# A change to a kernel

A Trainium2 kernel in Tile for eight cores. Each change is traced through the code before it is run; then its result is given, and at the end why.

## The inputs

From the reference program:

~~~python
kernel_name = 'mk_prb_d1_jaxref_r8_ab6775'
_drawn_inputs = setup_float32
def setup_float32(seed: int=0):
    np.random.seed(seed)
    _w = jnp.asarray
    def _L0_attn_setup():
        import jax, jax.numpy as jnp
        import numpy as np
        NUM_HEADS = 16
        PAD_ID = 0.0
        key = jax.random.key(0)
        ks = jax.random.split(key, 9)
        B, T, C = (2, 256, 128)
        x = jax.random.normal(ks[0], (B, T, C), dtype=jnp.float32)
        lim = (6.0 / (C + C)) ** 0.5
        def w(k):
            return jax.random.uniform(k, (C, C), dtype=jnp.float32, minval=-lim, maxval=lim)
        def b(k):
            return jax.random.uniform(k, (C,), dtype=jnp.float32)
        return {'x': x, 'wq_w': w(ks[1]), 'wq_b': b(ks[2]), 'wk_w': w(ks[3]), 'wk_b': b(ks[4]), 'wv_w': w(ks[5]), 'wv_b': b(ks[6]), 'wo_w': w(ks[7]), 'wo_b': b(ks[8])}
    _L0_attn_in = _L0_attn_setup()
    def _L0_ffn_setup():
        import jax, jax.numpy as jnp
        import numpy as np
        N_EXP = 8
        TOP_K = 2
        CAPACITY_FACTOR = 1.25
        key = jax.random.key(0)
        ks = jax.random.split(key, 5)
        B, T, D = (4, 128, 128)
        H = 4 * D
        E = N_EXP
        x = jax.random.normal(ks[0], (B, T, D), jnp.float32)
        gate_w = jax.random.normal(ks[1], (D, E), jnp.float32) * 0.02
        c_fc = jax.random.normal(ks[2], (E, D, H), jnp.float32) * 0.02
        fc_bias = jnp.zeros((E, 1, H), jnp.float32)
        c_proj = jax.random.normal(ks[3], (E, H, D), jnp.float32) * 0.02
        proj_bias = jnp.zeros((E, 1, D), jnp.float32)
        return dict(x=x, gate_w=gate_w, c_fc=c_fc, fc_bias=fc_bias, c_proj=c_proj, proj_bias=proj_bias)
    _L0_ffn_in = _L0_ffn_setup()
    _d = {'L0_attn_x': _L0_attn_in['x'], 'L0_attn_wq_w': _L0_attn_in['wq_w'], 'L0_attn_wq_b': _L0_attn_in['wq_b'], 'L0_attn_wk_w': _L0_attn_in['wk_w'], 'L0_attn_wk_b': _L0_attn_in['wk_b'], 'L0_attn_wv_w': _L0_attn_in['wv_w'], 'L0_attn_wv_b': _L0_attn_in['wv_b'], 'L0_attn_wo_w': _L0_attn_in['wo_w'], 'L0_attn_wo_b': _L0_attn_in['wo_b'], 'L0_ffn_gate_w': _L0_ffn_in['gate_w'], 'L0_ffn_c_fc': _L0_ffn_in['c_fc'], 'L0_ffn_fc_bias': _L0_ffn_in['fc_bias'], 'L0_ffn_c_proj': _L0_ffn_in['c_proj'], 'L0_ffn_proj_bias': _L0_ffn_in['proj_bias']}
    _x0 = _d['L0_attn_x']
    _d['L0_attn_x'] = jax.random.normal(jax.random.fold_in(jax.random.key(0), 1), (8, 512, 128), dtype=_x0.dtype)
    del _x0
    return _d
def setup_float32(seed=0):
    import zlib
    import numpy as np
    out = dict(_drawn_inputs(seed))
    spreads = {'L0_ffn_fc_bias': (0.0, 0.625), 'L0_ffn_proj_bias': (0.0, 0.1)}
    factors = {'L0_attn_wk_b': 8.0}
    for name, (base, spread) in spreads.items():
        noise = np.random.default_rng([zlib.crc32(name.encode()), seed]).standard_normal(out[name].shape)
        drawn = base * np.exp(spread * noise) if base else spread * noise
        out[name] = jnp.asarray(drawn.astype(out[name].dtype))
    for name, factor in factors.items():
        out[name] = (out[name] * factor).astype(out[name].dtype)
    return out
def setup_inputs():
    return {k: jnp.asarray(v).astype(jnp.bfloat16) for k, v in setup_float32(0).items()}
~~~

## The kernel

This version passes the check below.

~~~python
from contextlib import ExitStack
import numpy as np
import concourse.bass as bass
import concourse.tile as tile
from concourse import mybir
from concourse.libnrt import (
    PhysicalAddress,
    get_dma_mask_from_physical,
    logical_to_physical_core_id,
)
F32 = mybir.dt.float32
BF = mybir.dt.bfloat16
U32 = mybir.dt.uint32
ALU = mybir.AluOpType
ACTF = mybir.ActivationFunctionType
AX = mybir.AxisListType
ET = mybir.EngineType
GROUPS = [list(range(8))]
ALL = ("core_a", "core_b", "hbm")
C0 = 192
HC = C0 // 2
NS = 8 * C0
def input_shard_spec():
    return {"L0_attn_x": (ALL, None, None)}
def b3(ap, shape, pat, **kw):
    return ap.rearrange(pat, **kw).to_broadcast(shape)
def kernel(tc, ins, outs):
    nc = tc.nc
    x = ins["L0_attn_x"]
    out = outs[0]
    CAP = 1280.0
    SCALE = 8 ** -0.5
    V_ = nc.vector
    G_ = nc.gpsimd
    A_ = nc.scalar
    T_ = nc.tensor
    lt = np.zeros((8, 8), np.float32)
    for p in range(8):
        lt[p, :p] = 1.0
    lt_dram = nc.inline_tensor(lt, name="lt_tab")
    xgd = nc.dram_tensor("xgd", [NS + 1024, 128], BF)
    yd = nc.dram_tensor("yd", [NS, 128], BF)
    with (
        tc.sbuf_pool(name="const", bufs=1) as cp,
        tc.sbuf_pool(name="work", bufs=1) as wp,
        tc.sbuf_pool(name="pp", bufs=4) as pp,
        tc.psum_pool(name="psS", bufs=2) as psS,
        tc.psum_pool(name="psV", bufs=2) as psV,
        tc.psum_pool(name="psM", bufs=2) as psM,
        tc.manual_schedule(),
        ExitStack() as stack,
    ):
        Y = wp.tile([HC, 16, 128], BF, name="Y")
        Yg = wp.tile([128, 2, 4, 128], BF, name="Yg")
        xgT = wp.tile([128, 16, HC], BF, name="xgT")
        fin = [wp.tile([128, 256], BF, name=f"fin{h}") for h in range(2)]
        acc = wp.tile([128, 4, 128], F32, name="acc")
        NG = 18
        units = [("x", n) for n in range(NG)] + [("g", e) for e in range(8)] + [("x", n) for n in range(NG, 32)]
        live = {}
        pvs = {}
        def pre_unit(u):
            if u >= len(units):
                return
            kind, n = units[u]
            S = psS.tile([128, 4, 256], F32, name="S", tag="S")
            live[u] = [S, None]
            if kind == "x":
                j, g, kt = n // 8, n % 8 // 4, n % 4
                for i in range(2):
                    q = QH[j][g][:, 4 * i:4 * i + 4, :]
                    T_.matmul(S[:, 2 * i:2 * i + 2, :].rearrange("p a b -> p (a b)"),
                              lhsT=kT[g][:, 128 * kt:128 * (kt + 1)], rhs=q, start=True, stop=True)
            else:
                for t in range(4):
                    T_.matmul(S[:, t, 0:C0], lhsT=W1[:, n, t:512:4], rhs=xgT[:, 2 * n:2 * n + 2, :],
                              start=True, stop=True)
        def act_unit(u):
            kind, n = units[u]
            S = live[u][0]
            if kind == "x":
                P = pp.tile([128, 8, 128], BF, name="P", tag="P")
                A_.activation(P[:].rearrange("p h q -> p (h q)"), S[:].rearrange("p a b -> p (a b)"), ACTF.Exp, scale=SCALE)
            else:
                P = pp.tile([128, 4, C0], BF, name="H", tag="H")
                A_.activation(P[:], S[:, :, 0:C0], ACTF.Gelu)
            live[u][1] = P
        def post_unit(u):
            kind, n = units[u]
            P = live.pop(u)[1]
            if kind == "x":
                j, g, kt = n // 8, n % 8 // 4, n % 4
                if n % 8 == 0:
                    pvs[j] = psV.tile([128, 16, 9], F32, name="pv", tag="pv")
                for i in range(8):
                    h = 8 * g + i
                    T_.matmul(pvs[j][:, h, :], lhsT=P[:, i, :], rhs=V[:, kt, h, :],
                              start=(n % 8 == 0 and i == 0), stop=(kt == 3), skip_group_check=True)
            else:
                if n % 2 == 0:
                    pvs["y"] = psM.tile([HC, 4, 128], F32, name="y", tag="m")
                y = pvs["y"]
                for hf in range(2):
                    for t in range(4):
                        T_.matmul(y[:, 2 * (n % 2) + hf, :], lhsT=P[:, t, HC * hf:HC * (hf + 1)], rhs=W2[:, n, t, :],
                                  start=(t == 0), stop=(t == 3))
                if n % 2 == 1:
                    e2 = n // 2
                    V_.tensor_tensor(Y[:, 4 * e2:4 * e2 + 4, :].rearrange("p (e f) d -> p e f d", f=2),
                                     y[:].rearrange("p (e f) d -> p e f d", f=2),
                                     b3(pb[:, 2 * e2:2 * e2 + 2, :], [HC, 2, 2, 128], "p e (o d) -> p e o d", o=1), op=ALU.add)
                    nc.sync.dma_start(out=yd[4 * HC * e2:4 * HC * (e2 + 1), :].rearrange("(c p) d -> p c d", p=HC),
                                      in_=Y[:, 4 * e2:4 * e2 + 4, :])
        ot = {}
        def fin1(j):
            pv = pvs[j]
            rec = wp.tile([128, 16], F32, name=f"rec{j}")
            V_.reciprocal(rec[:], pv[:, :, 8])
            o = wp.tile([128, 16, 8], BF, name=f"o{j}")
            V_.tensor_tensor(o[:], pv[:, :, 0:8], b3(rec[:], [128, 16, 8], "p (h o) -> p h o", o=1), op=ALU.mult)
            ot[j] = o
        def fin2(j):
            pso = psM.tile([128, 128], BF, name="pso", tag="m")
            T_.transpose(pso[:], ot[j][:].rearrange("p h d -> p (h d)"), ident[:])
            oT = wp.tile([128, 128], BF, name=f"oT{j}")
            V_.tensor_scalar(oT[:], pso[:], colsT[:, 1:2], None, op0=ALU.add)
            ot[j] = oT
        def fin3(j, last):
            psa = psM.tile([128, 128], F32, name="psa", tag="m")
            T_.matmul(psa[:], lhsT=ot[j][:], rhs=WT[:, 3, :], start=True, stop=True)
            o_ = fin[j // 2][:, 128 * (j % 2):128 * (j % 2 + 1)] if last else acc[:, j, :]
            V_.tensor_tensor(o_, acc[:, j, :], psa[:], op=ALU.add)
        eps = cp.tile([128, 1], F32, name="eps")
        V_.memset(eps[:], 1e-5)
        ones = cp.tile([128, 128], BF, name="ones")
        V_.memset(ones[:], 1.0)
        scr = cp.tile([128, 1], F32, name="scr")
        A_.activation(scr[:], eps[:], ACTF.Exp)
        kT = [wp.tile([128, 512], BF, name=f"kT{s}") for s in range(2)]
        V_.memset(kT[0][64:128, :], 1.0)
        V_.memset(kT[1][0:64, :], 1.0)
        ones1 = cp.tile([1, 128], F32, name="ones1")
        V_.memset(ones1[:], 1.0)
        ident = cp.tile([128, 128], BF, name="ident")
        G_.memset(ident[:], 0.0)
        G_.affine_select(out=ident[:], in_=ident[:], compare_op=ALU.not_equal, fill=1.0, base=0,
                         pattern=[[-1, 128]], channel_multiplier=1)
        hm = cp.tile([128, 16], F32, name="hm")
        G_.memset(hm[:], 1.0)
        G_.affine_select(out=hm[:], in_=hm[:], compare_op=ALU.is_ge, fill=0.0, base=0,
                         pattern=[[-8, 16]], channel_multiplier=1)
        G_.affine_select(out=hm[:], in_=hm[:], compare_op=ALU.is_ge, fill=0.0, base=7,
                         pattern=[[8, 16]], channel_multiplier=-1)
        hx = [cp.tile([128, 8, 128], BF, name=f"hx{g}") for g in range(2)]
        for g in range(2):
            G_.tensor_copy(hx[g][:], b3(hm[:, 8 * g:8 * g + 8], [128, 8, 128], "p (h o) -> p h o", o=1))
        X = cp.tile([128, 4, 128], BF, name="X")
        nc.sync.dma_start(out=X[:], in_=x[:, :, :].rearrange("a (p j) c -> p (a j) c", j=4))
        W4 = [cp.tile([128, 128], BF, name=f"W4{i}") for i in range(4)]
        colb = cp.tile([128, 2], BF, name="colb")
        gw = cp.tile([128, 8], BF, name="gw")
        nc.sync.dma_start(out=W4[0][:], in_=ins["L0_attn_wq_w"][:, :])
        nc.sync.dma_start(out=W4[1][:], in_=ins["L0_attn_wk_w"][:, :])
        nc.sync.dma_start(out=colb[:, 0:1], in_=ins["L0_attn_wq_b"][:].rearrange("(c o) -> c o", o=1))
        nc.sync.dma_start(out=W4[2][:], in_=ins["L0_attn_wv_w"][:, :])
        nc.sync.dma_start(out=gw[:], in_=ins["L0_ffn_gate_w"][:, :])
        nc.sync.dma_start(out=W4[3][:], in_=ins["L0_attn_wo_w"][:, :])
        nc.sync.dma_start(out=colb[:, 1:2], in_=ins["L0_attn_wv_b"][:].rearrange("(c o) -> c o", o=1))
        W1 = cp.tile([128, 8, 512], BF, name="W1")
        nc.sync.dma_start(out=W1[:], in_=ins["L0_ffn_c_fc"][:, :, :].rearrange("e d h -> d e h"))
        pst = psV.tile([128, 2, 4, 128], BF, name="pst", tag="pv")
        pK = psV.tile([128, 384], F32, name="pK", tag="pv")
        psw = psM.tile([128, 4, 128], BF, name="psw", tag="m")
        pA = psM.tile([128, 296], F32, name="pA", tag="m")
        st = wp.tile([128, 4, 6], F32, name="st")
        mv = wp.tile([128, 4, 2], F32, name="mv")
        rstd = wp.tile([128, 4], F32, name="rstd")
        ve = wp.tile([128, 4], F32, name="ve")
        nhalf = cp.tile([128, 4], F32, name="nhalf")
        V_.memset(nhalf[:], -0.5)
        xn = wp.tile([128, 4, 128], BF, name="xn")
        xT = wp.tile([128, 512], BF, name="xT")
        xnT = wp.tile([128, 512], BF, name="xnT")
        qT = wp.tile([128, 512], BF, name="qT")
        colsT = cp.tile([128, 2], F32, name="colsT")
        WT = cp.tile([128, 4, 128], BF, name="WT")
        QH = [[wp.tile([128, 8, 128], BF, name=f"QH{a}{g}") for g in range(2)] for a in range(4)]
        S48 = [128, 4, 8]
        S248 = [128, 2, 4, 8]
        pre = wp.tile(S248, F32, name="pre")
        w = psS.tile([128, 512], F32, name="w", tag="S")
        def warmup(n):
            for _ in range(n):
                T_.matmul(w[:, 0:128], lhsT=ones[:], rhs=ones[:], start=True, stop=True)
        def norm(j):
            V_.tensor_scalar(xn[:, j, :], X[:, j, :], mv[:, j, 0:1], rstd[:, j:j + 1],
                             op0=ALU.subtract, op1=ALU.mult)
            T_.transpose(pst[:, 1, j, :], xn[:, j, :], ident[:])
        def qmask(j, g, lo=0, hi=8):
            V_.tensor_tensor(QH[j][g][:, lo:hi, :], b3(qT[:, 128 * j:128 * (j + 1)], [128, hi - lo, 128], "p (o q) -> p o q", o=1),
                             hx[g][:, lo:hi, :], op=ALU.mult)
        def rs(lo, hi):
            G_.tensor_scalar(ve[:, lo:hi], mv[:, lo:hi, 1], 1e-5, None, op0=ALU.add)
            G_.tensor_tensor(rstd[:, lo:hi], ve[:, lo:hi], nhalf[:, lo:hi], op=ALU.pow)
        warmup(17)
        for j in range(4):
            T_.transpose(pst[:, 0, j, :], X[:, j, :], ident[:])
        for i in range(2):
            T_.transpose(psw[:, i, :], W4[i][:], ident[:])
        warmup(4)
        V_.bn_stats(st[:, 0, :], X[:, 0, :])
        V_.bn_aggr(mv[:, 0, :], st[:, 0, :])
        rs(0, 1)
        A_.copy(WT[:, 0:2, :], psw[:, 0:2, :])
        V_.bn_stats(st[:, 1, :], X[:, 1, :])
        V_.bn_stats(st[:, 2, :], X[:, 2, :])
        norm(0)
        V_.bn_stats(st[:, 3, :], X[:, 3, :])
        for j in range(1, 4):
            V_.bn_aggr(mv[:, j, :], st[:, j, :])
        rs(1, 4)
        T_.transpose(psw[:, 2, :], W4[2][:], ident[:])
        warmup(2)
        V_.tensor_copy(colsT[:, 0:1], colb[:, 0:1])
        V_.tensor_copy(xnT[:, 0:128], pst[:, 1, 0, :])
        for i in range(2):
            T_.matmul(pA[:, 128 * i:128 * (i + 1)], lhsT=WT[:, i, :], rhs=xnT[:, 0:128], start=True, stop=True)
        warmup(3)
        A_.activation(qT[:, 0:128], pA[:, 0:128], ACTF.Identity, bias=colsT[:, 0:1], scale=1.0)
        A_.copy(kT[0][0:64, 0:128], pA[0:64, 128:256])
        A_.copy(kT[1][64:128, 0:128], pA[64:128, 128:256])
        V_.memset(pre[:, :, 0, :], 0.0)
        for j in range(1, 4):
            norm(j)
        warmup(4)
        qmask(0, 0, 0, 4)
        qmask(0, 0, 4, 8)
        A_.copy(xnT[:, 128:512], pst[:, 1, 1:4, :].rearrange("p a b -> p (a b)"))
        A_.copy(xT[:], pst[:, 0, :, :].rearrange("p a b -> p (a b)"))
        pre_unit(0)
        T_.matmul(pK[:], lhsT=WT[:, 1, :], rhs=xnT[:, 128:512], start=True, stop=True)
        V_.tensor_copy(kT[0][0:64, 128:512], pK[0:64, :])
        A_.copy(WT[:, 2, :], psw[:, 2, :])
        psg = pA[:, 256:296].rearrange("p (j e) -> p j e", e=8)
        for j in range(4):
            T_.matmul(psg[:, j, :], lhsT=xT[:, 128 * j:128 * (j + 1)], rhs=gw[:], start=True, stop=True)
        T_.matmul(psg[:, 4, :], lhsT=ones[:], rhs=gw[:], start=True, stop=True)
        T_.transpose(psw[:, 3, :], W4[3][:], ident[:])
        pre_unit(1)
        lg = wp.tile([128, 4, 8], F32, name="lg")
        km = wp.tile([128, 4], F32, name="km")
        V = wp.tile([128, 4, 16, 9], BF, name="V")
        V_.tensor_copy(lg[:], psg[:, 4:5, :].to_broadcast(S48))
        V_.tensor_tensor(km[:], X[:, :, 0], mv[:, :, 0], op=ALU.not_equal)
        V_.tensor_tensor(lg[:], lg[:], mv[:, :, 0:1].to_broadcast(S48), op=ALU.mult)
        V_.tensor_copy(V[:, :, :, 8], b3(km[:], [128, 4, 16], "p (j o) -> p j o", o=1))
        V_.tensor_tensor(lg[:], psg[:, 0:4, :], lg[:], op=ALU.subtract)
        V_.tensor_copy(WT[:, 3, :], psw[:, 3, :])
        psv = psM.tile([128, 4, 128], F32, name="psv", tag="m")
        for j in range(4):
            T_.matmul(psv[:, j, :], lhsT=xnT[:, 128 * j:128 * (j + 1)], rhs=WT[:, 2, :], start=True, stop=True)
        V_.tensor_copy(kT[1][64:128, 128:512], pK[64:128, :])
        def vcols(j):
            V_.tensor_scalar(V[:, j, :, 0:8], psv[:, j, :].rearrange("p (h d) -> p h d", d=8),
                             km[:, j:j + 1], None, op0=ALU.mult)
        psq = psM.tile([128, 384], F32, name="psq", tag="m")
        T_.matmul(psq[:], lhsT=WT[:, 0, :], rhs=xnT[:, 128:512], start=True, stop=True)
        upper = cp.tile([128, 128], BF, name="upper")
        G_.affine_select(out=upper[:], in_=ones[:], compare_op=ALU.is_gt, fill=0.0, base=0,
                         pattern=[[1, 128]], channel_multiplier=-1)
        iota8 = cp.tile([128, 8], F32, name="iota8")
        G_.iota(iota8[:], pattern=[[1, 8]], base=0, channel_multiplier=0, allow_small_or_imprecise_dtypes=True)
        eoff = cp.tile([128, 8], F32, name="eoff")
        G_.iota(eoff[:], pattern=[[C0, 8]], base=0, channel_multiplier=0, allow_small_or_imprecise_dtypes=True)
        trash = cp.tile([128, 2, 4], F32, name="trash")
        G_.iota(trash[:], pattern=[[512, 2], [128, 4]], base=NS, channel_multiplier=1, allow_small_or_imprecise_dtypes=True)
        Z = cp.tile([HC, 16, 128], BF, name="Z")
        G_.memset(Z[:], 0.0)
        nc.sync.dma_start(out=xgd[0:NS, :].rearrange("(c p) d -> p c d", p=HC), in_=Z[:])
        W1b = cp.tile([128, 8, 512], BF, name="W1b")
        nc.sync.dma_start(out=W1b[:], in_=ins["L0_ffn_c_fc"][:, 127:128, :].rearrange("e o h -> o e h").broadcast_to([128, 8, 512]))
        bo = cp.tile([128, 128], BF, name="bo")
        nc.sync.dma_start(out=bo[:], in_=ins["L0_attn_wo_b"][:].rearrange("(o c) -> o c", o=1).broadcast_to([128, 128]))
        W2 = cp.tile([128, 8, 4, 128], BF, name="W2")
        nc.sync.dma_start(out=W2[:], in_=ins["L0_ffn_c_proj"][:, :, :].rearrange("e (p t) d -> p e t d", t=4))
        pb = cp.tile([HC, 8, 128], BF, name="pb")
        nc.sync.dma_start(out=pb[:], in_=ins["L0_ffn_proj_bias"][:, :, :].rearrange("e o d -> o e d").broadcast_to([HC, 8, 128]))
        pid = nc.sync.partition_id()
        ltm = cp.tile([128, 8], F32, name="ltm")
        nc.sync.dma_start(out=ltm[:], in_=lt_dram[bass.ds(pid, 1), :].broadcast_to([128, 8]))
        m8 = wp.tile([128, 4, 8], F32, name="m8")
        i8 = wp.tile([128, 4, 8], U32, name="i8")
        i8f = wp.tile([128, 2, 4], F32, name="i8f")
        oh = wp.tile(S248, F32, name="oh")
        tot = wp.tile([128, 2, 8], BF, name="tot")
        lower = wp.tile([128, 2, 8], F32, name="lower")
        mine = wp.tile([1, 16], F32, name="mine")
        slot = wp.tile([128, 2, 4], F32, name="slot")
        vk = wp.tile([128, 2, 4], F32, name="vk")
        sidx = wp.tile([128, 2, 4], U32, name="sidx")
        gidx = wp.tile([128, 2, 4], U32, name="gidx")
        xs = wp.tile([128, 4, 128], BF, name="xs")
        XG = wp.tile([HC, 16, 128], BF, name="XG")
        every = wp.tile([1, 8, 16], F32, name="every")
        outbuf = [cp.tile([128, 8, 256], BF, name=f"outbuf{h}") for h in range(2)]
        dl = wp.tile([128, 4], F32, name="dl")
        ed = wp.tile([128, 4], F32, name="ed")
        wk = wp.tile([128, 2, 4], F32, name="wk")
        wf = wp.tile([128, 2, 4], F32, name="wf")
        G_.tensor_copy(xs[:], xn[:])
        G_.memset(xs[:, :, 127:128], 1.0)
        for h in range(2):
            G_.memset(outbuf[h][:], 0.0)
        def route_a():
            for j in range(4):
                V_.max(m8[:, j, :], lg[:, j, :])
            vcols(0)
            for j in range(4):
                V_.max_index(i8[:, j, :], m8[:, j, :], lg[:, j, :])
            vcols(1)
            V_.tensor_copy(i8f[:].rearrange("p k j -> p j k"), i8[:, :, 0:2])
            vcols(2)
            V_.tensor_tensor(oh[:], b3(iota8[:], S248, "p (a b e) -> p a b e", a=1, b=1),
                             b3(i8f[:], S248, "p k (j o) -> p k j o", o=1), op=ALU.is_equal)
            vcols(3)
            V_.tensor_copy(pre[:, :, 1, :], oh[:, :, 0, :])
            V_.tensor_tensor(pre[:, :, 2, :], oh[:, :, 0, :], oh[:, :, 1, :], op=ALU.add)
            qmask(0, 1, 0, 4)
            V_.tensor_tensor(pre[:, :, 3, :], pre[:, :, 2, :], oh[:, :, 2, :], op=ALU.add)
            qmask(0, 1, 4, 8)
            V_.tensor_tensor(tot[:], pre[:, :, 3, :], oh[:, :, 3, :], op=ALU.add)
            V_.tensor_scalar(qT[:, 128:512], psq[:], colsT[:, 0:1], None, op0=ALU.add)
        def route_b():
            psc = psM.tile([128, 2, 16], F32, name="psc", tag="m")
            T_.matmul(psc[:, 0, :], lhsT=upper[:], rhs=tot[:].rearrange("p k e -> p (k e)"), start=True, stop=True)
            T_.matmul(psc[:, 1, :], lhsT=ones[:], rhs=tot[:].rearrange("p k e -> p (k e)"), start=True, stop=True)
            V_.tensor_copy(lower[:], psc[:, 0, :].rearrange("p (k e) -> p k e", k=2))
            V_.tensor_copy(mine[:], psc[0:1, 1, :])
            V_.tensor_tensor(pre[:], pre[:], b3(lower[:], S248, "p k (o e) -> p k o e", o=1), op=ALU.add)
            qmask(1, 0, 0, 2)
            a48 = wp.tile(S48, F32, name="a48")
            V_.tensor_tensor(a48[:], pre[:, 0], pre[:, 1], op=ALU.add)
            qmask(1, 0, 2, 4)
            tmp2 = wp.tile(S248, F32, name="tmp2")
            V_.tensor_tensor(tmp2[:], oh[:], b3(a48[:], S248, "p (o j) e -> p o j e", o=1), op=ALU.mult)
            qmask(1, 0, 4, 6)
            V_.tensor_reduce(vk[:], tmp2[:], axis=AX.X, op=ALU.add)
            qmask(1, 0, 6, 8)
            V_.scalar_tensor_tensor(slot[:], i8f[:], float(C0), vk[:], op0=ALU.mult, op1=ALU.add)
            V_.tensor_scalar(vk[:], vk[:], float(C0), None, op0=ALU.is_lt)
            sd = wp.tile([128, 2, 4], F32, name="sd")
            V_.tensor_tensor(sd[:], slot[:], trash[:], op=ALU.subtract)
            V_.tensor_tensor(sd[:], sd[:], vk[:], op=ALU.mult)
            V_.tensor_tensor(sidx[:], sd[:], trash[:], op=ALU.add)
            V_.tensor_tensor(gidx[:], slot[:], vk[:], op=ALU.mult)
            sent = []
            for k in range(2):
                for j in range(4):
                    i_ = G_.indirect_dma_start(xgd[:, :], bass.IndirectOffsetOnAxis(sidx[:, k, j:j + 1], 0),
                                               xs[:, j, :], None)
                    for o_ in sent:
                        tc.declare_no_dep(i_.ins, o_.ins, reason="every pick has a row of its own")
                    sent.append(i_)
        def w1_bias():
            V_.tensor_tensor(W1[:], W1[:], W1b[:], op=ALU.subtract)
            nc.sync.dma_start(out=W1[127:128, :, :], in_=ins["L0_ffn_fc_bias"][:, :, :].rearrange("e o h -> o e h"))
            nc.sync.dma_start(out=XG[:], in_=xgd[0:NS, :].rearrange("(c p) d -> p c d", p=HC))
        def exchange(cc):
            inc = cc.remote_dma_broadcast_einops(every[:], mine[:], remote_sem=cc.sems[2], repeat="R p f -> S p R f")
            cc.wait_inc(cc.sems[2], inc, acquire=[every[:]])
            G_.tensor_tensor(acc[:], X[:], b3(bo[:], [128, 4, 128], "p (o c) -> p o c", o=1), op=ALU.add)
        def weights_a():
            V_.tensor_tensor(dl[:], m8[:, :, 1], m8[:, :, 0], op=ALU.subtract)
            V_.tensor_tensor(dl[:], dl[:], rstd[:], op=ALU.mult)
            A_.activation(ed[:], dl[:], ACTF.Exp)
        def weights_b():
            V_.tensor_scalar(wk[:, 1, :], ed[:], 1.0, None, op0=ALU.add)
            V_.reciprocal(wk[:, 0, :], wk[:, 1, :])
            V_.tensor_tensor(wk[:, 1, :], wk[:, 0, :], ed[:], op=ALU.mult)
            pse = psM.tile([128, 8, 16], F32, name="pse", tag="m")
            T_.matmul(pse[:].rearrange("p r e -> p (r e)"), lhsT=ones1[:], rhs=every[:].rearrange("p r e -> p (r e)"),
                      start=True, stop=True)
            cnt = wp.tile([128, 8, 16], F32, name="cnt")
            V_.tensor_tensor(cnt[:], pse[:], b3(ltm[:], [128, 8, 16], "p (r o) -> p r o", o=1), op=ALU.mult)
            base = wp.tile([128, 2, 8], F32, name="base")
            V_.tensor_reduce(base[:].rearrange("p k e -> p (k e)"), cnt[:].rearrange("p r e -> p e r"), axis=AX.X, op=ALU.add)
            tot1 = wp.tile([128, 8], F32, name="tot1")
            V_.tensor_reduce(tot1[:], pse[:, :, 0:8].rearrange("p r e -> p e r"), axis=AX.X, op=ALU.add)
            V_.tensor_tensor(base[:, 1, :], base[:, 1, :], tot1[:], op=ALU.add)
            V_.tensor_tensor(pre[:], pre[:], b3(base[:], S248, "p k (o e) -> p k o e", o=1), op=ALU.add)
            keep = wp.tile(S248, F32, name="keep")
            V_.tensor_scalar(keep[:], pre[:], CAP, None, op0=ALU.is_lt)
            V_.tensor_tensor(keep[:], keep[:], oh[:], op=ALU.mult)
            V_.tensor_reduce(wf[:], keep[:], axis=AX.X, op=ALU.add)
            V_.tensor_tensor(wf[:], wf[:], wk[:], op=ALU.mult)
            V_.tensor_tensor(wf[:], wf[:], vk[:], op=ALU.mult)
        def moe_in(hh):
            ps = psM.tile([128, 8, HC], BF, name=f"psxg{hh}", tag="m")
            for c in range(8):
                T_.transpose(ps[:, c, :], XG[:, 8 * hh + c, :], ident[0:HC, 0:HC])
            V_.tensor_copy(xgT[:, 8 * hh:8 * hh + 8, :], ps[:])
        def gather():
            for j in range(4):
                for k in range(2):
                    G_.indirect_dma_start(Yg[:, k, j, :], None, yd[:, :],
                                          bass.IndirectOffsetOnAxis(gidx[:, k, j:j + 1], 0))
        def combine(j, last):
            V_.scalar_tensor_tensor(acc[:, j, :], Yg[:, 0, j, :], wf[:, 0, j:j + 1], acc[:, j, :], op0=ALU.mult, op1=ALU.add)
            o_ = fin[j // 2][:, 128 * (j % 2):128 * (j % 2 + 1)] if last else acc[:, j, :]
            V_.scalar_tensor_tensor(o_, Yg[:, 1, j, :], wf[:, 1, j:j + 1], acc[:, j, :], op0=ALU.mult, op1=ALU.add)
        def ship(h):
            for arm in tc.SwitchCoreId([ET.Pool], n=256):
                r = arm.logical % 8
                src = logical_to_physical_core_id(arm.logical, arm.node_id_4, trn_type="TRN2")
                dst = logical_to_physical_core_id(arm.logical - r, arm.node_id_4, trn_type="TRN2")
                pa = PhysicalAddress.from_phys(dst)
                cc.remote_dma(outbuf[h][:, r, :], fin[h][:], remote_sem=cc.sems[h], pid=pa.pnc,
                              routing_id=arm.pa.rid, dma_engine_mask=get_dma_mask_from_physical(src, dst))
                if r == 0:
                    n = 0
                    for rr in range(8):
                        s2 = logical_to_physical_core_id(arm.logical + rr, arm.node_id_4, trn_type="TRN2")
                        n += bin(get_dma_mask_from_physical(s2, dst)).count("1")
                    cc.wait_inc(cc.sems[h], n, acquire=[outbuf[h][:]])
            ov = out[:, :, :].rearrange("r (p q) c -> p r (q c)", p=128)
            nc.sync.dma_start(out=ov[:, :, 256 * h:256 * (h + 1)], in_=outbuf[h][:])
        route_a()
        cc = stack.enter_context(tc.collective(replica_groups=GROUPS, sems=3,
                                               shared_outs=[every[:], outbuf[0][:], outbuf[1][:]]))
        xu = {n: u for u, (k, n) in enumerate(units) if k == "x"}
        gu = {n: u for u, (k, n) in enumerate(units) if k == "g"}
        hooks = {}
        def at(u, f, *a):
            hooks.setdefault(u, []).append((f, a))
        at(2, route_b)
        at(2, lambda: V_.tensor_copy(colsT[:, 1:2], colb[:, 1:2]))
        at(5, lambda: w1_bias())
        at(7, qmask, 1, 1)
        at(8, weights_a)
        at(9, exchange, cc)
        at(11, qmask, 2, 0)
        at(14, qmask, 2, 1)
        at(17, qmask, 3, 0)
        at(17, qmask, 3, 1)
        for j in range(4):
            at(xu[8 * j + 7], fin1, j)
            if j < 3:
                at(xu[8 * j + 7] + 1, fin2, j)
                at(xu[8 * j + 7] + 2, fin3, j, False)
        at(gu[0] - 4, moe_in, 0)
        at(gu[0] - 3, moe_in, 1)
        at(gu[0] - 3, weights_b)
        at(gu[7], gather)
        for u in range(len(units)):
            act_unit(u)
            pre_unit(u + 2)
            post_unit(u)
            for f, a_ in hooks.get(u, []):
                f(*a_)
        for j in range(2):
            combine(j, True)
        ship(0)
        combine(2, True)
        combine(3, False)
        fin2(3)
        fin3(3, True)
        ship(1)
~~~

## The check

Each version is built for the chip and then run in the instruction-level simulator with its race detector on. The run must end, and the outputs must be finite and agree with the reference within bounds. A version can fail by a data race, a semaphore race, a deadlock, NaN or inf, wrong values, a read of memory that it has not written, or a refusal by the build. The simulator fills memory that was never written with NaN and refuses most reads of bytes that still belong to an earlier tile. Tile gives a tile its slot at its first write; tiles of one tag take their slots in the order in which the code first writes them, while other ready work may be reordered; a deadlock over slots is found when the kernel is built. The race detector takes semaphore waits and drains, with what follows from them, as order. Queue order serves between TensorE's matmuls and transposes, except in the row-tile case below; on another engine it does not order a compute instruction's write after an earlier compute instruction's read, whatever the distance. It also counts as data races, when nothing orders them, two engines on one PSUM bank and 32-partition quadrant, reads included; two matmuls from different row tiles of one tiling mode into one bank and quadrant; and two Pool instructions in which different Q7 cores both read or both write the same 16 partitions, the cores being counted from each operand's start partition. A wait on an engine's compute instruction covers its earlier compute instructions. Most reads of SBUF or PSUM bytes last written under another tensor's name are refused, padding included.

## Change 1, to the kernel above

~~~diff
--- before.py
+++ after.py
@@ -11,6 +11,7 @@
 F32 = mybir.dt.float32
 BF = mybir.dt.bfloat16
 U32 = mybir.dt.uint32
+F16 = mybir.dt.float16
 ALU = mybir.AluOpType
 ACTF = mybir.ActivationFunctionType
 AX = mybir.AxisListType
@@ -38,7 +39,6 @@
     for p in range(8):
         lt[p, :p] = 1.0
     lt_dram = nc.inline_tensor(lt, name="lt_tab")
-    xgd = nc.dram_tensor("xgd", [NS + 1024, 128], BF)
     yd = nc.dram_tensor("yd", [NS, 128], BF)
     with (
         tc.sbuf_pool(name="const", bufs=1) as cp,
@@ -52,10 +52,10 @@
     ):
         Y = wp.tile([HC, 16, 128], BF, name="Y")
         Yg = wp.tile([128, 2, 4, 128], BF, name="Yg")
-        xgT = wp.tile([128, 16, HC], BF, name="xgT")
+        xgT = wp.tile([128, NS], BF, name="xgT")
         fin = [wp.tile([128, 256], BF, name=f"fin{h}") for h in range(2)]
         acc = wp.tile([128, 4, 128], F32, name="acc")
-        NG = 18
+        NG = 12
         units = [("x", n) for n in range(NG)] + [("g", e) for e in range(8)] + [("x", n) for n in range(NG, 32)]
         live = {}
         pvs = {}
@@ -73,7 +73,7 @@
                               lhsT=kT[g][:, 128 * kt:128 * (kt + 1)], rhs=q, start=True, stop=True)
             else:
                 for t in range(4):
-                    T_.matmul(S[:, t, 0:C0], lhsT=W1[:, n, t:512:4], rhs=xgT[:, 2 * n:2 * n + 2, :],
+                    T_.matmul(S[:, t, 0:C0], lhsT=W1[:, n, t:512:4], rhs=xgT[:, C0 * n:C0 * (n + 1)],
                               start=True, stop=True)
         def act_unit(u):
             kind, n = units[u]
@@ -135,7 +135,7 @@
         ones = cp.tile([128, 128], BF, name="ones")
         V_.memset(ones[:], 1.0)
         scr = cp.tile([128, 1], F32, name="scr")
-        A_.activation(scr[:], eps[:], ACTF.Exp)
+        A_.activation(scr[:], eps[:], ACTF.Sqrt)
         kT = [wp.tile([128, 512], BF, name=f"kT{s}") for s in range(2)]
         V_.memset(kT[0][64:128, :], 1.0)
         V_.memset(kT[1][0:64, :], 1.0)
@@ -152,8 +152,9 @@
         G_.affine_select(out=hm[:], in_=hm[:], compare_op=ALU.is_ge, fill=0.0, base=7,
                          pattern=[[8, 16]], channel_multiplier=-1)
         hx = [cp.tile([128, 8, 128], BF, name=f"hx{g}") for g in range(2)]
-        for g in range(2):
+        def hxfill(g):
             G_.tensor_copy(hx[g][:], b3(hm[:, 8 * g:8 * g + 8], [128, 8, 128], "p (h o) -> p h o", o=1))
+        hxfill(0)
         X = cp.tile([128, 4, 128], BF, name="X")
         nc.sync.dma_start(out=X[:], in_=x[:, :, :].rearrange("a (p j) c -> p (a j) c", j=4))
         W4 = [cp.tile([128, 128], BF, name=f"W4{i}") for i in range(4)]
@@ -167,7 +168,13 @@
         nc.sync.dma_start(out=W4[3][:], in_=ins["L0_attn_wo_w"][:, :])
         nc.sync.dma_start(out=colb[:, 1:2], in_=ins["L0_attn_wv_b"][:].rearrange("(c o) -> c o", o=1))
         W1 = cp.tile([128, 8, 512], BF, name="W1")
-        nc.sync.dma_start(out=W1[:], in_=ins["L0_ffn_c_fc"][:, :, :].rearrange("e d h -> d e h"))
+        W1b = cp.tile([128, 8, 512], BF, name="W1b")
+        nc.sync.dma_start(out=W1[127:128, :, :], in_=ins["L0_ffn_fc_bias"][:, :, :].rearrange("e o h -> o e h"))
+        for h in range(2):
+            sl = slice(4 * h, 4 * h + 4)
+            nc.sync.dma_start(out=W1[0:127, sl, :], in_=ins["L0_ffn_c_fc"][sl, 0:127, :].rearrange("e d h -> d e h"))
+            nc.sync.dma_start(out=W1b[0:127, sl, :],
+                              in_=ins["L0_ffn_c_fc"][sl, 127:128, :].rearrange("e o h -> o e h").broadcast_to([127, 4, 512]))
         pst = psV.tile([128, 2, 4, 128], BF, name="pst", tag="pv")
         pK = psV.tile([128, 384], F32, name="pK", tag="pv")
         psw = psM.tile([128, 4, 128], BF, name="psw", tag="m")
@@ -210,15 +217,18 @@
         warmup(4)
         V_.bn_stats(st[:, 0, :], X[:, 0, :])
         V_.bn_aggr(mv[:, 0, :], st[:, 0, :])
-        rs(0, 1)
-        A_.copy(WT[:, 0:2, :], psw[:, 0:2, :])
+        A_.activation(ve[:, 0:1], mv[:, 0, 1:2], ACTF.Sqrt, bias=eps[:], scale=1.0)
+        A_.activation(scr[:], ve[:, 0:1], ACTF.Exp, scale=0.0)
         V_.bn_stats(st[:, 1, :], X[:, 1, :])
         V_.bn_stats(st[:, 2, :], X[:, 2, :])
+        V_.reciprocal(rstd[:, 0:1], ve[:, 0:1])
         norm(0)
+        V_.tensor_copy(WT[:, 0:2, :], psw[:, 0:2, :])
         V_.bn_stats(st[:, 3, :], X[:, 3, :])
         for j in range(1, 4):
             V_.bn_aggr(mv[:, j, :], st[:, j, :])
         rs(1, 4)
+        hxfill(1)
         T_.transpose(psw[:, 2, :], W4[2][:], ident[:])
         warmup(2)
         V_.tensor_copy(colsT[:, 0:1], colb[:, 0:1])
@@ -270,15 +280,8 @@
                          pattern=[[1, 128]], channel_multiplier=-1)
         iota8 = cp.tile([128, 8], F32, name="iota8")
         G_.iota(iota8[:], pattern=[[1, 8]], base=0, channel_multiplier=0, allow_small_or_imprecise_dtypes=True)
-        eoff = cp.tile([128, 8], F32, name="eoff")
-        G_.iota(eoff[:], pattern=[[C0, 8]], base=0, channel_multiplier=0, allow_small_or_imprecise_dtypes=True)
-        trash = cp.tile([128, 2, 4], F32, name="trash")
-        G_.iota(trash[:], pattern=[[512, 2], [128, 4]], base=NS, channel_multiplier=1, allow_small_or_imprecise_dtypes=True)
-        Z = cp.tile([HC, 16, 128], BF, name="Z")
-        G_.memset(Z[:], 0.0)
-        nc.sync.dma_start(out=xgd[0:NS, :].rearrange("(c p) d -> p c d", p=HC), in_=Z[:])
-        W1b = cp.tile([128, 8, 512], BF, name="W1b")
-        nc.sync.dma_start(out=W1b[:], in_=ins["L0_ffn_c_fc"][:, 127:128, :].rearrange("e o h -> o e h").broadcast_to([128, 8, 512]))
+        rowno = cp.tile([128, C0], F16, name="rowno")
+        G_.iota(rowno[:], pattern=[[1, C0]], base=1, channel_multiplier=0, allow_small_or_imprecise_dtypes=True)
         bo = cp.tile([128, 128], BF, name="bo")
         nc.sync.dma_start(out=bo[:], in_=ins["L0_attn_wo_b"][:].rearrange("(o c) -> o c", o=1).broadcast_to([128, 128]))
         W2 = cp.tile([128, 8, 4, 128], BF, name="W2")
@@ -297,10 +300,11 @@
         mine = wp.tile([1, 16], F32, name="mine")
         slot = wp.tile([128, 2, 4], F32, name="slot")
         vk = wp.tile([128, 2, 4], F32, name="vk")
-        sidx = wp.tile([128, 2, 4], U32, name="sidx")
         gidx = wp.tile([128, 2, 4], U32, name="gidx")
         xs = wp.tile([128, 4, 128], BF, name="xs")
-        XG = wp.tile([HC, 16, 128], BF, name="XG")
+        G = wp.tile([128, 4, NS], BF, name="G")
+        ohs = wp.tile(S48, F32, name="ohs")
+        rsel = wp.tile(S48, F32, name="rsel")
         every = wp.tile([1, 8, 16], F32, name="every")
         outbuf = [cp.tile([128, 8, 256], BF, name=f"outbuf{h}") for h in range(2)]
         dl = wp.tile([128, 4], F32, name="dl")
@@ -340,38 +344,36 @@
             qmask(1, 0, 0, 2)
             a48 = wp.tile(S48, F32, name="a48")
             V_.tensor_tensor(a48[:], pre[:, 0], pre[:, 1], op=ALU.add)
+            V_.tensor_tensor(ohs[:], oh[:, 0], oh[:, 1], op=ALU.add)
             qmask(1, 0, 2, 4)
+            V_.scalar_tensor_tensor(rsel[:], a48[:], 1.0, ohs[:], op0=ALU.add, op1=ALU.mult)
+            qmask(1, 0, 4, 8)
+        def route_c():
             tmp2 = wp.tile(S248, F32, name="tmp2")
-            V_.tensor_tensor(tmp2[:], oh[:], b3(a48[:], S248, "p (o j) e -> p o j e", o=1), op=ALU.mult)
-            qmask(1, 0, 4, 6)
+            V_.tensor_tensor(tmp2[:], oh[:], b3(rsel[:], S248, "p (o j) e -> p o j e", o=1), op=ALU.mult)
             V_.tensor_reduce(vk[:], tmp2[:], axis=AX.X, op=ALU.add)
-            qmask(1, 0, 6, 8)
             V_.scalar_tensor_tensor(slot[:], i8f[:], float(C0), vk[:], op0=ALU.mult, op1=ALU.add)
-            V_.tensor_scalar(vk[:], vk[:], float(C0), None, op0=ALU.is_lt)
-            sd = wp.tile([128, 2, 4], F32, name="sd")
-            V_.tensor_tensor(sd[:], slot[:], trash[:], op=ALU.subtract)
-            V_.tensor_tensor(sd[:], sd[:], vk[:], op=ALU.mult)
-            V_.tensor_tensor(sidx[:], sd[:], trash[:], op=ALU.add)
-            V_.tensor_tensor(gidx[:], slot[:], vk[:], op=ALU.mult)
-            sent = []
-            for k in range(2):
-                for j in range(4):
-                    i_ = G_.indirect_dma_start(xgd[:, :], bass.IndirectOffsetOnAxis(sidx[:, k, j:j + 1], 0),
-                                               xs[:, j, :], None)
-                    for o_ in sent:
-                        tc.declare_no_dep(i_.ins, o_.ins, reason="every pick has a row of its own")
-                    sent.append(i_)
-        def w1_bias():
-            V_.tensor_tensor(W1[:], W1[:], W1b[:], op=ALU.subtract)
-            nc.sync.dma_start(out=W1[127:128, :, :], in_=ins["L0_ffn_fc_bias"][:, :, :].rearrange("e o h -> o e h"))
-            nc.sync.dma_start(out=XG[:], in_=xgd[0:NS, :].rearrange("(c p) d -> p c d", p=HC))
+            V_.tensor_scalar(vk[:], vk[:], float(C0), None, op0=ALU.is_le)
+            V_.scalar_tensor_tensor(gidx[:], slot[:], 1.0, vk[:], op0=ALU.subtract, op1=ALU.mult)
+            V_.tensor_tensor(dl[:], m8[:, :, 1], m8[:, :, 0], op=ALU.subtract)
+            V_.tensor_tensor(dl[:], dl[:], rstd[:], op=ALU.mult)
+        def hot(e):
+            for j in range(4):
+                V_.tensor_scalar(G[:, j, C0 * e:C0 * (e + 1)], rowno[:], rsel[:, j, e:e + 1], None, op0=ALU.is_equal)
+        def moe_in(t):
+            n = 2 * C0
+            ps = psM.tile([128, n], F32, name=f"psxg{t}", tag="m")
+            for j in range(4):
+                T_.matmul(ps[:], lhsT=xs[:, j, :], rhs=G[:, j, n * t:n * (t + 1)], start=(j == 0), stop=(j == 3))
+            V_.tensor_copy(xgT[:, n * t:n * (t + 1)], ps[:])
+        def w1_bias(t):
+            sl = slice(2 * t, 2 * t + 2)
+            G_.tensor_tensor(W1[0:127, sl, :], W1[0:127, sl, :], W1b[0:127, sl, :], op=ALU.subtract)
         def exchange(cc):
             inc = cc.remote_dma_broadcast_einops(every[:], mine[:], remote_sem=cc.sems[2], repeat="R p f -> S p R f")
             cc.wait_inc(cc.sems[2], inc, acquire=[every[:]])
             G_.tensor_tensor(acc[:], X[:], b3(bo[:], [128, 4, 128], "p (o c) -> p o c", o=1), op=ALU.add)
         def weights_a():
-            V_.tensor_tensor(dl[:], m8[:, :, 1], m8[:, :, 0], op=ALU.subtract)
-            V_.tensor_tensor(dl[:], dl[:], rstd[:], op=ALU.mult)
             A_.activation(ed[:], dl[:], ACTF.Exp)
         def weights_b():
             V_.tensor_scalar(wk[:, 1, :], ed[:], 1.0, None, op0=ALU.add)
@@ -394,11 +396,6 @@
             V_.tensor_reduce(wf[:], keep[:], axis=AX.X, op=ALU.add)
             V_.tensor_tensor(wf[:], wf[:], wk[:], op=ALU.mult)
             V_.tensor_tensor(wf[:], wf[:], vk[:], op=ALU.mult)
-        def moe_in(hh):
-            ps = psM.tile([128, 8, HC], BF, name=f"psxg{hh}", tag="m")
-            for c in range(8):
-                T_.transpose(ps[:, c, :], XG[:, 8 * hh + c, :], ident[0:HC, 0:HC])
-            V_.tensor_copy(xgT[:, 8 * hh:8 * hh + 8, :], ps[:])
         def gather():
             for j in range(4):
                 for k in range(2):
@@ -432,24 +429,30 @@
         hooks = {}
         def at(u, f, *a):
             hooks.setdefault(u, []).append((f, a))
-        at(2, route_b)
-        at(2, lambda: V_.tensor_copy(colsT[:, 1:2], colb[:, 1:2]))
-        at(5, lambda: w1_bias())
-        at(7, qmask, 1, 1)
-        at(8, weights_a)
-        at(9, exchange, cc)
+        at(3, route_b)
+        at(3, hot, 0)
+        at(3, hot, 1)
+        at(3, qmask, 1, 1)
+        at(4, lambda: [w1_bias(t) for t in range(4)])
+        at(4, exchange, cc)
+        for t in range(1, 4):
+            at(4, hot, 2 * t)
+            at(4, hot, 2 * t + 1)
+            at(5 + t, moe_in, t - 1)
+        at(8, route_c)
+        at(9, moe_in, 3)
+        at(9, lambda: V_.tensor_copy(colsT[:, 1:2], colb[:, 1:2]))
+        at(10, weights_a)
         at(11, qmask, 2, 0)
-        at(14, qmask, 2, 1)
-        at(17, qmask, 3, 0)
+        at(11, qmask, 2, 1)
+        at(14, qmask, 3, 0)
         at(17, qmask, 3, 1)
         for j in range(4):
             at(xu[8 * j + 7], fin1, j)
             if j < 3:
                 at(xu[8 * j + 7] + 1, fin2, j)
                 at(xu[8 * j + 7] + 2, fin3, j, False)
-        at(gu[0] - 4, moe_in, 0)
-        at(gu[0] - 3, moe_in, 1)
-        at(gu[0] - 3, weights_b)
+        at(gu[0] + 2, weights_b)
         at(gu[7], gather)
         for u in range(len(units)):
             act_unit(u)
~~~

### Trace

1. Hunks in order.
- `F16` is added. `xgd` is removed. `xgT` becomes [128, 1536], `NG` becomes 12, and the `rhs` of the expert units is now a flat slice.
- `scr` is warmed with Sqrt, and `hx` is filled in two calls.
- `W1` is loaded as row 127 plus two halves of rows 0–126. `W1b` is loaded as [0:127] halves.
- Token block 0 gets its `rstd` through ScalarE Sqrt and a VectorE reciprocal. The `psw`→`WT` copy moves to VectorE.
- `eoff`, `trash`, `Z`, `sidx` and `XG` are removed. `rowno`, `G`, `ohs` and `rsel` are added.
- Routing is split into `route_b`, `hot` and `route_c`. `moe_in` becomes matmuls in tag "m", and `w1_bias` runs on GpSimd.
- The hook table is renumbered, the `colsT[:, 1:2]` copy included.

2. Unit numbers. With `NG = 12`, x 0–11 sit at u = 0–11, g 0–7 at u = 12–19, and x 12–31 at u = 20–39. So `xu[7]` = 7, `xu[15]` = 23, `gu[0]` = 12 and `gu[7]` = 19. Each trip runs `act_unit(u)`, `pre_unit(u+2)`, `post_unit(u)`, then the hooks of u.

3. W1. Row 127 comes from `W1[127:128, :, :]` and rows 0–126 from the two `c_fc` loads with `sl` 0:4 and 4:8. `w1_bias(t)` at u = 4 covers pairs 0:2 to 6:8 on partitions 0–126 and reads `W1b[0:127]`, which is fully written. The first reader is `pre_unit(12)`, at u = 10. All operands are in SBUF, which GpSimd can reach. A 127-partition DMA may run on one engine; its 127 × 4 runs of 1 KiB are about 508 descriptors, far below the 65,535 limit.

4. Norm of block 0. `ve[:, 0:1]` = sqrt(var + `eps`), and `eps` was memset earlier. `V_.reciprocal(rstd[:, 0:1], ve[:, 0:1])` precedes `norm(0)`. The second `scr` activation, with scale 0.0, gives exp(0) = 1. `rs(1, 4)` fills columns 1–3, so all of `rstd` exists before `route_c` reads it.

5. `hx[1]`. `hxfill(1)` is printed before `route_a`, whose `qmask(0, 1, ...)` is its first reader. `WT[:, 0:2]` is written by VectorE before the first `pA` matmul. Then `psw[:, 2, :]` is transposed later in code order, and the same-bank dependency is tracked by the framework.

6. One-hot values. `rowno` holds 1 to 192, exact in fp16. `rsel` = (a48 + 1)·ohs, which is 0 where the expert is not picked, so it matches nothing there, and a rank above 192 also matches nothing. The scalar `rsel[:, j, e:e + 1]` is [128,1] fp32. `hot(0)` and `hot(1)` run at u = 3 after `route_b`; `hot(2..7)` run at u = 4. For e = 7 the slice is 1344:1536, the end of `G`.

7. `moe_in`. The tile is 384 fp32 = 1536 bytes, inside one 2 KiB bank. `start=(j == 0)` opens one group of four matmuls. Trips: t = 0 at u = 6, 1 at 7, 2 at 8, 3 at 9. Output columns 0:384 up to 1152:1536 fill `xgT`. `pre_unit(12)` at u = 10 reads 0:192 and finds it written. The contraction runs over tokens, so channels land on partitions as `rhs` needs. `xs` was filled before `route_a`, with channel 127 equal to 1, so row 127 carries the bias.

8. `route_c` at u = 8. `vk` = a + 1 of the pick; the kept test `is_le` 192 equals the old a < 192. `gidx` = (192·i + a + 1 − 1)·vk, the old index. `dl` is ready before `weights_a` at u = 10, and `weights_b` at u = 14 reads `ed`, `every`, `vk` and `m8` after their writers.

9. Slots of tag "m" (two). At u = 12–13 `y` pair 0 lives and is read at 13. `y` pair 1 starts at u = 14, then `pse` takes the slot freed by pair 0. Pair 2 at u = 16 takes the slot of `pse`, read at 14. No cycle appears. `pvs[1]` opens at u = 8 and is read by `fin1(1)` at u = 23; `pv` of j = 2 opens at u = 24. `pvs[0]` is read at u = 7.

10. `QH` tiles. `QH[1][0]` is written at u = 3 and read from `pre_unit(8)` at u = 6. `QH[1][1]` is written at 3 and its first unit, x 12, is prepared at u = 18. `QH[2][*]` is written at 11, `QH[3][0]` at 14, `QH[3][1]` at 17, each before its readers.

11. Exchange at u = 4. `mine` is written in `route_b` at u = 3. The wait on `cc.sems[2]` acquires `every`, and the same line also writes `acc` before `fin3(0)` at u = 9. The other two semaphores keep their uses.

12. Is the moved `colsT` copy still ahead of its reader? `colsT[:, 1:2]` has one writer, now `at(9, lambda: V_.tensor_copy(colsT[:, 1:2], colb[:, 1:2]))`. The preamble writes only `colsT[:, 0:1]`. The reader is `V_.tensor_scalar(oT[:], pso[:], colsT[:, 1:2], None, op0=ALU.add)` in `fin2`. The loop registers `at(xu[8 * j + 7] + 1, fin2, j)`; for j = 0 that is u = 7 + 1 = 8. So `fin2(0)` is emitted at u = 8 and the copy at u = 9. The old hook was at u = 2.

13. Can scheduling rescue this? Dependencies follow the emitted order: the read comes first, so the later copy is a write after a read and must wait for it. `manual_schedule` is also on. Column 1 of `colsT` has no earlier writer under any name: pool `cp` has `bufs=1` and `colsT` keeps its own tag. The bytes are therefore unwritten, filled with NaN, when `fin2(0)` reads them. `oT0` would carry that into `fin3(0)`, `acc[:, 0, :]` and the output.

14. Space: `G` adds 12,288 bytes per partition, while `XG` and `Z` give back 8,192 and `trash`, `eoff` a little more. The growth is small.

15. Weighing. Routing, bias, banks and slots hold. The one fault found is certain on every schedule: `fin2(0)` at u = 8 reads `colsT[:, 1:2]` one unit before its only write. The read of never-written memory is met before any NaN could reach an output, so the forecast is a failure by uninitialised read, with NaN as its possible visible form.

Verdict before the run: it reads memory that it has not written, or goes out of bounds (chance of passing: 4 in 100).

### Result

The version read memory that it had not written, or went out of bounds.

~~~text
concourse.bass_interp.WorkerFailure: Worker process crashed during simulation: 1 (exit code 1), 2 (exit code 1), 3 (exit code 1), 4 (exit code 1), 5 (exit code 1), 6 (exit code 1), 7 (exit code 1), 8 (exit code 1)
Worker 1 raised RuntimeError: Attempt to read data for sbuf tensor colsT_180 (id: 40) accessed memory that's uninitialized
(The other workers' errors are in this exception's `raised`, and on stderr.)
~~~

## Trying a fix

Steps 12 and 13 already found this fault. The message names `colsT_180`, the tile `colsT`, whose column 1 `fin2(0)` reads at u = 8 while the moved hook writes it only at u = 9; all eight workers stop. The copy has to be emitted before u = 8.

~~~diff
--- before.py
+++ after.py
@@ -442,5 +442,5 @@
         at(8, route_c)
         at(9, moe_in, 3)
-        at(9, lambda: V_.tensor_copy(colsT[:, 1:2], colb[:, 1:2]))
+        at(7, lambda: V_.tensor_copy(colsT[:, 1:2], colb[:, 1:2]))
         at(10, weights_a)
         at(11, qmask, 2, 0)
~~~

The copy at u = 7 is emitted before `fin2(0)` at u = 8, and `colb[:, 1:2]` was loaded in the preamble, so column 1 is written before every reader. No tile or space is added. What remains is a fault that the early stop hid: the Pool instructions on partitions 0 to 126, or numeric bounds. Steps 6 to 9 hold on recount, so a pass is likely. Chance of passing: 85 in 100.

The patched version passed the check.

The pass confirms that emitting the copy at u = 7 is enough. The try asked for more than is needed in "before u = 8": the copy need only be emitted before `fin2(0)`, and `at(8, ...)` at its place in the table would also be, since the hook of `fin2` is registered later. Its "Steps 6 to 9 hold on recount" is too wide as well: step 8 names a wrong operand, as said below. It cures the fault: `fin2(0)` now depends on a write of the bias column, and no hand-written wait or loosened check is involved. It gives up two of the seven units by which the change had postponed the copy, and nothing else. No other printed place needs mending. The other hunks passed only together, none alone, and the patched version was not run on a chip.

## Why change 1 failed

The deciding rule, that unwritten bytes may as a rule not be read, is the checker's; the order comes from the code, since tracked dependencies follow emission. In the first kernel `fin2(0)` also ran at u = 8, and `at(2, ...)` protected it. By the code a chip would be harmed too: `oT0` would take whatever the column held in place of the `L0_attn_wv_b` bias, and carry it to the output (not run).

The trace in hindsight. The forecast was right, and by the real cause. Step 12 decided it, and step 13 correctly ruled out a rescue by scheduling. Two side remarks are false. Step 8 says `weights_b` at u = 14 "reads `ed`, `every`, `vk` and `m8`": it does not read `m8`, which `route_c` uses for `dl`; it also reads `pre`, `oh` and `ltm`. Step 11 says "the same line also writes `acc`": `acc` is written by a separate statement of `exchange`, `G_.tensor_tensor(acc[:], X[:], ...)`. Neither touches the finding. The patched version differs from the failing one only in this hook, so its pass settles, for the simulator, the doubts about `hot`, `W1` and `route_c`.

To carry over. When a change renumbers a table of hooks, list for each moved write the unit of its first reader and confirm that the write is emitted earlier, column by column where a tile is filled in parts.
